# A change to a kernel

A Trainium2 kernel in raw Bass. Each change is traced through the code before it is run; then its result is given, and at the end why.

## The inputs

The reference program's inputs, by name, type and shape:

~~~text
x: float32 [16, 128, 128]
cond_1024: float32 [16, 128]
L0_cond_Wx: float32 [128, 512]
L0_cond_Wh: float32 [128, 512]
L0_cond_b: float32 [512]
L0_attn_W_theta: float32 [32, 128]
L0_attn_W_phi: float32 [32, 128]
L0_attn_W_g: float32 [128, 128]
L0_cond2_Wx: float32 [128, 512]
L0_cond2_Wh: float32 [128, 512]
L0_cond2_b: float32 [512]
L0_ffn_W1: float32 [128, 512]
L0_ffn_b1: float32 [512]
L0_ffn_W2: float32 [512, 128]
L0_ffn_b2: float32 [128]
~~~

## The kernel

This version passes the check below. Parts that the changes do not touch are left out, as marked.

~~~python
import math
from contextlib import ExitStack
import concourse.bass as bass
from concourse import mybir
def build(nc, x, cond, l1_wx, l1_wh, l1_b, w_theta, w_phi, w_g,
          l2_wx, l2_wh, l2_b, f_w1, f_b1, f_w2, f_b2, out):
    f32 = mybir.dt.float32
    bf16 = mybir.dt.bfloat16
    f16 = mybir.dt.float16
    ALU = mybir.AluOpType
    ACT = mybir.ActivationFunctionType
    NB, T, D = x.shape
    H = D
    LAT = w_theta.shape[0]
    P = 128
    CH = P // NB
# ... lines 17 to 22 left out
    GI, GF, GO, GG = range(4)
    SEEDED = [GG, GI, GO]
    SC_OUT = 1.0 / math.sqrt(D)
    Z_UNIT = 2.0 ** 10
# ... lines 27 to 30 left out
    with ctx:
        def sb(name, shape, dt=f32):
            return ctx.enter_context(nc.sbuf_tensor(name, shape, dt))
        def ps(name):
            return ctx.enter_context(nc.psum_tensor(name, [P, 512], f32))
        def sem(name):
            return ctx.enter_context(nc.semaphore(name))
        x_rows = sb("x_rows", [P, 2, D])
        xT = sb("xT", [P, NCH + 1, P])
        x2T = sb("x2T", [P, NCH + 1, P])
        xin = sb("xin", [P, 2, P])
        xres = sb("xres", [P, 2, P])
        ident = sb("ident", [P, P])
# ... lines 44 to 54 stand in the diff
        w_inv = sb("w_inv", [P, 1])
        units = sb("units", [P, 2])
        exponent = sb("exponent", [P, 1], i32)
        scale = [sb(f"scale{n}", [P, 4]) for n in (1, 2)]
        unit_fill = [sb(f"unit_fill{n}", [P, NB]) for n in (1, 2)]
        ogate_h = sb("ogate_h", [P, NB])
        seeds = [sb(f"seeds{n}", [P, 3, P]) for n in (1, 2)]
        wh_parts = [sb(f"wh_parts{n}", [P, 2, 4 * H], f16) for n in (1, 2)]
        wh_rest = sb("wh_rest", [P, 4 * H])
        whf = [sb(f"whf{n}", [P, H]) for n in (1, 2)]
# ... lines 65 to 71 left out
        fgate = sb("fgate", [P, NB])
        ogate = sb("ogate", [P, NB])
        scan = sb("scan", [P, 4 * NB])
        h_hi = sb("h_hi", [P, STEPS, NB], f16)
        h_lo = sb("h_lo", [P, STEPS, NB], f16)
        warm = sb("warm", [P, 1])
        warm_w = sb("warm_w", [P, P], bf16)
        zeros = sb("zeros", [P, 2 * P], bf16)
        ring = sb("ring", [P, STEPS, NB])
        hist = sb("hist", [P, 2, P])
        hist_late = sb("hist_late", [P, NB, T - STEPS])
        rows = sb("rows", [P, 2, 2 * D])
        rows_t = sb("rows_t", [P, NB, 2 * D])
# ... lines 85 to 87 left out
        batch_of = sb("batch_of", [NB, P])
        same_batch = sb("same_batch", [P, 2 * P])
        scores = sb("scores", [P, 2 * P])
        p_batch = sb("p_batch", [P, NB, D])
        relu = sb("relu", [P, NJ, P])
        y_sb = sb("y_sb", [P, 2, D])
        fbank = [ps("fbank0"), ps("fbank1")]
        gbank, ibank, cell = ps("gbank"), ps("ibank"), ps("cell")
        bankU, bankV, bankY = ps("bankU"), ps("bankV"), ps("bankY")
        c_scan, tanhc = cell[:, 0:2 * NB], cell[:, 2 * NB:3 * NB]
        c_psum = c_scan.rearrange("p (b k) -> p b k", k=2)[:, :, 1]
        scan_mul, scan_add = scan[:, 0:2 * NB], scan[:, 2 * NB:4 * NB]
# ... lines 100 to 102 left out
        def shared_cols(p, g):
            if g == GO:
                return bankV[:, (2 + p) * P:(3 + p) * P]
            return (gbank if g == GG else ibank)[:, p * P:(p + 1) * P]
        ident_ready = sem("ident_ready")
        weights2_loaded = sem("weights2_loaded")
        cond_loaded = sem("cond_loaded")
        rows_loaded = [sem("rows_loaded0"), sem("rows_loaded1")]
        x_transposed = sem("x_transposed")
# ... lines 112 to 125 stand in the diff
        f_ready = [sem("f_ready1"), sem("f_ready2")]
        g_ready = [sem("g_ready1"), sem("g_ready2")]
        i_ready = [sem("i_ready1"), sem("i_ready2")]
        o_ready = [sem("o_ready1"), sem("o_ready2")]
        f_done = [sem("f_done1"), sem("f_done2")]
        scan_inputs = [sem("scan_inputs1"), sem("scan_inputs2")]
        h_inputs = [sem("h_inputs1"), sem("h_inputs2")]
        scale_made = [sem("scale_made1"), sem("scale_made2")]
        top_ready = [sem("top_ready1"), sem("top_ready2")]
        wh2_loaded = sem("wh2_loaded")
        units_set = sem("units_set")
        ring_cleared = sem("ring_cleared")
        o_done = [sem("o_done1"), sem("o_done2")]
# ... lines 139 to 142 left out
        parts_ready = [sem("parts_ready1"), sem("parts_ready2")]
# ... lines 144 to 173 left out
        def gate_cols(g):
            return slice(g * H, (g + 1) * H)
# ... lines 176 to 178 left out
            return scale[layer][:, 0:1]
        def w_unit(layer):
            return scale[layer][:, 1:2]
        def h_back(layer):
            return scale[layer][:, 2:3]
        def pair_back(layer):
# ... lines 185 to 205 stand in the diff
            def move_rows(c, slot):
                sp.wait_ge(rows_kept, c + 3 + (c == NCH - 1))
                sp.dma_start(rows_t[c * CH:(c + 1) * CH, :, :], rows[:, slot, :]).then_inc(rows_moved[slot], 16)
            for c in range(NCH):
                if c < NCH - 1:
                    sp.wait_ge(x_transposed, c + 1)
                    sp.dma_start(x_rows[:, c % 2, :], x_ctb[min(c + 2, NCH - 1)]).then_inc(rows_loaded[c % 2], 16)
# ... lines 213 to 215 left out
            sp.sem_inc(y_stored[0], 16)
            sp.sem_inc(y_stored[1], 32)
            for slot in range(2):
                sp.sem_inc(xres_loaded[slot], 16)
                sp.sem_inc(xin_loaded[slot], 16)
            sp.wait_ge(x2_done, NB // 2)
            def bring(i, half):
                c = i * 2 + half
                sp.wait_ge(y_ready, c)
                sp.dma_start(xres[:, half:half + 1, :], x2T[:, bass.ds(c, 1), :]).then_inc(xres_loaded[half], 16)
                sp.wait_ge(x2_projected, c)
                sp.dma_start(xin[:, 1 - half:2 - half, :], x2T[:, bass.ds(c + 1, 1), :]
                             ).then_inc(xin_loaded[1 - half], 16)
            def store(c, slot, count):
                sp.wait_ge(y_copied, count + 1)
                sp.dma_start(out_tb[c], y_sb[:, slot, :]).then_inc(y_stored[slot], 16)
            sp.dma_start(xres[:, 1, :], x2T[:, 1, :]).then_inc(xres_loaded[1], 16)
            store(0, 0, 2)
            with sp.Fori(1, ITER) as i:
                bring(i, 0)
                c1 = sp.snap(i * 2 - 1)
                sp.wait_ge(y_copied, c1 + 3)
                sp.dma_start(out_tb[bass.ds(c1, 1)].rearrange("o t b d -> (o t) b d"), y_sb[:, 1, :]
                             ).then_inc(y_stored[1], 16)
                bring(i, 1)
                c2 = sp.snap(i * 2)
                sp.wait_ge(y_copied, c2 + 3)
                sp.dma_start(out_tb[bass.ds(c2, 1)].rearrange("o t b d -> (o t) b d"), y_sb[:, 0, :]
                             ).then_inc(y_stored[0], 16)
            store(NCH - 1, 1, NCH + 1)
            for slot in range(2):
# ... lines 247 to 252 stand in the diff
                                    pattern=[[-1, P]], channel_multiplier=1).then_inc(ident_ready, 1)
            nc.gpsimd.memset(wtp[:], 0.0).then_inc(wtp_cleared, 1)
            pool.wait_ge(wtp_cleared, 1)
# ... lines 256 to 264 stand in the diff
            pool.dma_start(w2[:], f_w2.rearrange("(j p) d -> p j d", p=P)).then_inc(weights2_loaded, 16)
            pool.dma_start(b1[:], f_b1.rearrange("(j p) -> p j", p=P),
                           allow_slow_non_contiguous=True).then_inc(weights2_loaded, 16)
            pool.dma_start(b2[:], f_b2.unsqueeze(0).broadcast_to([P, D])).then_inc(weights2_loaded, 16)
            nc.gpsimd.memset(x2T[:, NCH, :], 0.0).then_inc(set2_ready, 1)
            nc.gpsimd.memset(rows[:, 0, :], 0.0).then_inc(rows_cleared, 1)
        UP_BANKS = [bankU, gbank, fbank[0], cell]
        @block.tensor
        def _(pe):
            def gate_out(p, g):
                return fbank[p][:, 0:P] if g == GF else shared_cols(p, g)
# ... lines 276 to 282 stand in the diff
                                        start=False, stop=False, skip_group_check=True)
            warm_four = warm_w[:].unsqueeze(1).broadcast_to([P, 4, P])
            warm_three = warm_w[:].unsqueeze(1).broadcast_to([P, 3, P])
            def keep_warm(n):
                for k in range(n):
                    nc.tensor.matmul(fbank[k % 2][:, :], warm_w[:], warm_four, start=True, stop=True)
            def fill(p, n):
                for _ in range(n):
                    nc.tensor.matmul(fbank[1 - p][:, P:4 * P], warm_w[:], warm_three, start=False, stop=True,
                                     skip_group_check=True)
            def initial(layer, g):
                return nc.tensor.matmul(step_out(0, 0, g), wh[layer][:, gate_cols(g)], h0[:], start=False,
                                        stop=True, skip_group_check=True)
            def top_product(layer, out, made=2):
                pe.wait_ge(scale_made[layer], made)
                nc.tensor.matmul(out, ones[:], w_diag[:], start=True, stop=True).then_inc(top_ready[layer], 1)
            def step(layer, s, count, o_parts=None, after_seeds={}, x2_read=None):
                p, t = s // CH, s % CH
                def passes(h, g, parts):
                    if h is h_hi and 0 in parts and g in after_seeds:
                        pe.wait_ge(seeded, after_seeds[g])
                    for part in parts:
                        last = nc.tensor.matmul(step_out(p, t, g), wh_parts[layer][:, part, gate_cols(g)],
                                                h[:, (s - 1) % STEPS, :],
                                                start=False, stop=True, skip_group_check=True)
                    return last
                pe.wait_ge(h_ready[layer], count)
                nc.tensor.matmul(step_out(p, t, GF), whf[layer][:], ring[:, (s - 1) % STEPS, :],
                                 start=False, stop=True, skip_group_check=True).then_inc(f_ready[layer], 1)
                pe.wait_ge(hi_ready[layer], count)
                passes(h_hi, GG, (0, 1))
                passes(h_hi, GI, (0,))
                pe.wait_ge(lo_ready[layer], count)
                passes(h_lo, GG, (0, 1)).then_inc(g_ready[layer], 1)
                passes(h_hi, GI, (1,))
                passes(h_lo, GI, (0, 1)).then_inc(i_ready[layer], 1)
                if o_parts:
                    pe.wait_ge(parts_ready[layer], o_parts)
                if x2_read:
                    pe.wait_ge(x2_first, x2_read)
                passes(h_hi, GO, (0, 1))
# ... lines 324 to 353 stand in the diff
            pe.wait_ge(attn_w_loaded, 48)
            nc.tensor.matmul(bankY[:, 0:P], wtp[:, 1, :], wtp[:, 0, :], start=True, stop=True)
            nc.tensor.matmul(bankY[:, 2 * P:3 * P], wtp[:, 0, :], wtp[:, 1, :], start=True, stop=True)
            nc.tensor.transpose(bankY[:, P:2 * P], wg_rows[:], ident[:])
            pe.wait_ge(batch_ready, 1)
            nc.tensor.matmul(bankY[:, 3 * P:4 * P], batch_of[:], batch_of[:], start=True, stop=True
# ... lines 360 to 364 left out
            def score_products(c0, keys, q0, n):
                return nc.tensor.matmul(bankY[:, 2 * P + c0:2 * P + c0 + n], keys, queries[:, q0:q0 + n],
                                        start=True, stop=True)
            def early_attention(values, c0, q0, n):
                return nc.tensor.matmul(bankV[:, q0:q0 + n], values, scores[:, c0:c0 + n],
                                        start=False, stop=True, skip_group_check=True)
            def rhs(i, p):
                return xT[:, bass.ds(i * 2 + (p + 1), 1), :].rearrange("p c n -> p (c n)")
            def beside1(i, s, first=False, last=False):
                p, t = s // CH, s % CH
                if t == 0:
                    pe.wait_ge(rows_loaded[1 - p], i * 16 + 16 * (p + 1))
                    nc.tensor.transpose(bankU[:, 0:P], x_rows[:, 1 - p, :], ident[:]).then_inc(x_transposed, 1)
                if s == 2 and first:
# ... lines 379 to 384 stand in the diff
                    if first and s == 0:
                        pe.wait_ge(scale_made[0], 3)
                    bias_gate(int(last), 1 - p, GF)
                if t == 2:
                    pe.wait_ge(xT_kept, i * 2 + (p + 2))
                    nc.tensor.matmul(bankU[:, 0:2 * P], proj_at[:], first_two, start=True, stop=True
                                     ).then_inc(queries_ready, 1)
                if t == 4:
                    pe.wait_ge(queries_kept, i * 2 + (p + 1))
                    pe.wait_ge(rows_kept, i * 2 + (p + 2))
                    score_products(0, ring[:, CH * (1 - p):CH * (2 - p), :].rearrange("p t b -> p (t b)"), 0, 2 * P
                                   ).then_inc(scores_ready, 1)
# ... lines 397 to 406 stand in the diff
                if last:
                    fill(p, {2: 1, 3: 1, 4: 1}.get(t, 0))
                    due = {3: (GG,), 5: (GI,), 7: (GO,)}
                elif first and p == 0:
                    due = {3: (GG,), 4: (GI,), 5: (GO,)}
                else:
                    due = {3: (GG, GI), 4: (GO,)}
                for g in due.get(t, ()):
                    pe.wait_ge(seeded, t - 2 if first and p == 0 else i * 6 + (3 * p + 3))
                    pe.wait_ge(o_done[0], i * STEPS + (s + 1))
                    if last:
                        initial(1, g)
                    else:
                        project_gate(0, 1 - p, g, rhs(i, p))
                if first and s < 3:
                    pe.wait_ge(o_done[0], s + 1)
                    bias_gate(0, 1, SEEDED[s]).then_inc(bias_spread, 1)
                if t == 6:
                    pe.wait_ge(scores_kept, i * 2 + (p + 1))
                    pe.wait_ge(o_done[0], i * STEPS + (s + 1))
                    early_attention(rows[:, p, D:2 * D], 0, 0, 2 * P)
            def seeds_before(c, t):
# ... lines 429 to 435 stand in the diff
                         {SEEDED[s - 3]: s - 2} if 3 <= s <= 5 else {})
# ... lines 437 to 444 stand in the diff
                    beside1(i, s)
            for s in range(STEPS):
                if s == CH - 1:
                    pe.wait_ge(set2_ready, SET2)
                step(0, s, (ITER - 1) * STEPS + s, after_seeds=seeds_before(NCH - 2 + s // CH, s % CH))
                beside1(ITER - 1, s, last=s >= CH)
# ... lines 451 to 453 left out
            nc.tensor.matmul(bankU[:, D:2 * D], last_keys, proj[:, 1, :], start=True, stop=True
                             ).then_inc(rows_ready, 1)
            nc.tensor.matmul(fbank[1][:, 0:D], last_keys, proj[:, 0, :], start=True, stop=True).then_inc(rows_ready, 1)
            fill(1, 1)
# ... lines 458 to 461 left out
            bias_gate(1, 1, GF)
            fill(1, 1)
            pe.wait_ge(x2_first, 1)
            project_gate(1, 0, GG, x2T[:, 0, :]).then_inc(g_ready[1], 1)
            project_gate(1, 0, GI, x2T[:, 0, :]).then_inc(i_ready[1], 1)
            project_gate(1, 0, GO, x2T[:, 0, :]).then_inc(o_ready[1], 1)
            project_gate(1, 0, GF, x2T[:, 0, :]).then_inc(f_ready[1], 1)
            pe.sem_inc(x2_projected, 1)
            pe.wait_ge(parts_ready[1], PARTS[1])
            def outer_pair(q):
                if q >= 1:
                    pe.wait_ge(p_kept, q)
                for k in range(2):
                    last = nc.tensor.matmul(bankU[:, P * k:P * k + P],
# ... lines 476 to 479 left out
            def attend_pair(q):
# ... lines 481 to 483 left out
                for k in range(2):
                    last = nc.tensor.matmul(bankY[:, LATE * k:LATE * k + LATE],
# ... lines 486 to 488 left out
            def ffn_up(half, j, bank=bankU):
# ... lines 490 to 493 left out
            def ffn_down(j):
                return nc.tensor.matmul(bankY[:, 0:D], relu[:, j, :], w2[:, j, :], start=False, stop=(j == NJ - 1))
            def residual(x2):
                return nc.tensor.matmul(bankY[:, 0:D], x2, ident[:], start=True, stop=False)
            for s in range(STEPS):
                if s > 0:
                    step(1, s, s, x2_read=2 if s == 2 else None,
                         after_seeds={2: {GG: 3 * NCH + 1, GI: 3 * NCH + 2}, 3: {GO: 3 * NCH + 3},
                                      12: {GG: 3 * NCH + 4, GI: 3 * NCH + 5}, 13: {GO: 3 * NCH + 6}}.get(s, {}))
                if s == 0:
                    nc.tensor.matmul(bankU[:, 0:D], hist[:, 0, :], proj[:, 1, :], start=True, stop=True
# ... lines 505 to 507 left out
                if s == 1:
                    pe.wait_ge(rows0_kept, 1)
                    pe.wait_ge(scores_kept, NCH + 2)
                    fill(0, 2)
# ... lines 512 to 517 left out
                if 2 <= s < 2 + NB // 2:
# ... lines 519 to 521 left out
                if 4 <= s < 4 + NB // 2:
                    attend_pair(s - 4)
                if s in (10, 11, 12):
                    if s == 10:
                        pe.wait_ge(p_kept, NB // 2)
# ... lines 527 to 530 left out
                if s == 13:
                    bias_gate(1, 0, GF)
                    project_gate(1, 0, GF, x2T[:, 2, :])
                fill(s // CH, {2: 1, 12: 1, 13: 1, 14: 1, 15: 2}.get(s, 0))
                if s in (2, 3):
                    for g in ((GG,), (GI, GO))[s - 2]:
# ... lines 537 to 541 left out
                if s == 12:
                    pe.wait_ge(x2_done, NB // 2)
                    pe.wait_ge(seeded, 3 * NCH + 5)
                    pe.wait_ge(o_done[1], 13)
                    project_gate(1, 0, GG, x2T[:, 2, :])
                    project_gate(1, 0, GI, x2T[:, 2, :])
                if s == 13:
                    pe.wait_ge(seeded, 3 * NCH + 6)
                    pe.wait_ge(o_done[1], 14)
                    project_gate(1, 0, GO, x2T[:, 2, :]).then_inc(x2_projected, 1)
# ... lines 552 to 560 left out
            with pe.Fori(1, ITER) as i:
                for s in range(STEPS):
# ... lines 563 to 582 left out
                    if t == 5:
                        pe.wait_ge(relu_done, c * 4 + 3)
                        ffn_down(2)
                        fill(p, FILL2[t])
# ... lines 587 to 590 left out
                    if t == 2:
                        bias_gate(1, 1 - p, GF)
                        project_gate(1, 1 - p, GF, xin[:, 1 - p, :])
                    if t != 5:
                        fill(p, FILL2[t])
                    if t in (3, 6, 7):
                        pe.wait_ge(seeded, c * 3 + (3 * NCH + {3: 1, 6: 2, 7: 3}[t]))
                        pe.wait_ge(o_done[1], i * STEPS + (s + 1))
                        last = project_gate(1, 1 - p, {3: GG, 6: GI, 7: GO}[t], xin[:, 1 - p, :])
# ... lines 600 to 611 left out
                    pe.wait_ge(relu_done, 4 * NCH + 1 + j // 2)
                else:
                    pe.wait_ge(relu_act_done, 1 + j // 2)
                last = ffn_down(j)
            last.then_inc(y_ready, 1)
        @block.scalar
# ... lines 618 to 631 stand in the diff
                    act.wait_ge(scale_made[0], SCALED)
                    nc.scalar.mul(proj[:, 0, :], bankY[:, 0:P], pair_back(0))
                    nc.scalar.mul(proj[:, 1, :], bankY[:, P:2 * P], h_back(0))
                else:
                    nc.scalar.mul(proj_at[:], bankY[:, 2 * P:3 * P], pair_back(0)).then_inc(rows_kept, 1)
            def set_layer2(s):
                if s == 4:
                    act.wait_ge(weights2_loaded, 96)
                    nc.scalar.mul(wx[1][:, 0:2 * H], wx[1][:, 0:2 * H], Z_UNIT).then_inc(set2_ready, 1)
# ... lines 641 to 648 stand in the diff
                    nc.scalar.mul(whf[1][:], wh[1][:, gate_cols(GF)], w_unit(1)).then_inc(parts_ready[1], 1)
                if s == 15:
                    nc.scalar.mul(w1[:], w1[:], h_back(1)).then_inc(set2_ready, 1)
            def step(layer, s, n, first=False, opening=False):
                p, t = s // CH, s % CH
                n1 = n + 1
                if opening:
                    act.sem_inc(f_done[layer], 1)
                else:
                    act.wait_ge(f_ready[layer], n1)
                    nc.scalar.activation(fgate[:], fbank[p][:, NB * t:NB * t + NB],
# ... lines 660 to 672 stand in the diff
                act.wait_ge(c_ready[layer], n1)
                nc.scalar.activation(tanhc, c_psum, ACT.Tanh).then_inc(h_inputs[layer], 1)
            def keep_rows(slot, i, c, bank=bankY):
                act.wait_ge(rows_moved[slot], i * 16 + 16)
                act.wait_ge(rows_ready, c + 1)
                nc.scalar.copy(rows[:, slot, :], bank[:, 0:2 * D]).then_inc(rows_kept, 1)
# ... lines 679 to 684 left out
            def beside1(i, s, first=False, last=False):
                p, t = s // CH, s % CH
                if first and s == 6:
                    act.wait_ge(bias_spread, 6)
                    nc.scalar.copy(seeds[1][:].rearrange("p k n -> p (k n)"), bankU[:, 0:3 * P]
                                   ).then_inc(seeds2_kept, 1)
                if t < 2 and not (first and s < 2):
                    seed(int(last), p, ((0, 1), (2,))[t])
                if t == 1:
                    c = at(act, i * 2 + (p + 1))
                    act.wait_ge(x_transposed, i * 2 + (p + 2))
                    nc.scalar.mul(xT[:, bass.ds(c, 1), :].rearrange("p c n -> p (c n)"),
                                  bankU[:, 0:P], Z_UNIT).then_inc(xT_kept, 1)
                if t == 2 and s == 2 and first:
                    act.wait_ge(rows_cleared, 1)
                    nc.scalar.copy(same_batch[:].rearrange("p (c n) -> p c n", c=2),
                                   bankY[:, 3 * P:4 * P].unsqueeze(1).broadcast_to([P, 2, P])).then_inc(rows_kept, 1)
                elif t == 2:
                    keep_rows(p, i, i * 2 + p)
                if t == 3:
                    act.wait_ge(queries_ready, i * 2 + (p + 1))
                    nc.scalar.copy(queries[:], bankU[:, 0:2 * P]).then_inc(queries_kept, 1)
                if first and 2 <= s <= 4:
                    keep_seeds(s - 2)
            for s in range(STEPS):
                step(0, s, s, first=s == 0, opening=s == 0)
                beside1(0, s, first=True)
# ... lines 712 to 723 left out
            nc.scalar.copy(rows[:, 0, D:2 * D], bankU[:, D:2 * D]).then_inc(rows_kept, 1)
            act.wait_ge(rows_ready, NCH + 2)
            nc.scalar.copy(rows[:, 0, 0:D], fbank[1][:, 0:D]).then_inc(rows_kept, 1)
            for s in range(STEPS):
                step(1, s, s, opening=s == 0)
                if s == 0:
                    act.wait_ge(rows0_ready, 1)
                    nc.scalar.copy(rows0[:], bankU[:, 0:D]).then_inc(rows0_kept, 1)
                seed(1, s // CH, {1: (0, 1), 2: (2,), 11: (0, 1), 12: (2,)}.get(s, ()))
                if 2 <= s < 2 + NB // 2:
                    q = s - 2
                    act.wait_ge(outer_ready, q + 1)
                    nc.scalar.copy(p_batch[:, 2 * q:2 * q + 2, :].rearrange("p a n -> p (a n)"),
                                   bankU[:, 0:2 * D]).then_inc(p_kept, 1)
# ... lines 738 to 740 left out
                    if s % CH < 3:
                        seed(1, s // CH, (s % CH,))
            for j in (1, 3):
                act.wait_ge(hidden_ready, NCH + 1 + j)
                nc.scalar.activation(relu[:, j, :], UP_BANKS[j][:, P * j:P * j + P], ACT.Relu,
                                     bias=b1[:, j:j + 1]).then_inc(relu_act_done, 1)
# ... lines 747 to 753 stand in the diff
            nc.vector.memset(hist[:, 0:2, :], 0.0).then_inc(ring_cleared, 1)
            nc.vector.memset(units[:, 0:1], 0.5 * W_LOW * 2.0 ** 5).then_inc(units_set, 1)
            nc.vector.memset(units[:, 1:2], 0.5 * W_LOW * 2.0 ** -5).then_inc(units_set, 1)
            nc.vector.memset(exponent[:], EXPONENT).then_inc(units_set, 1)
            dve.wait_ge(ident_ready, 2)
            nc.vector.tensor_copy(batch_of[:].rearrange("p (t b) -> p t b", b=NB),
                                  ident[0:NB, 0:NB].unsqueeze(1).broadcast_to([NB, CH, NB])).then_inc(batch_ready, 1)
            nc.vector.memset(scan[:], 0.0).then_inc(scan_inputs[0], 1)
            def most_of(out, cols, layer, loaded):
                dve.wait_ge(loaded, 16)
                nc.vector.tensor_reduce(out, wh[layer][:, cols], axis=mybir.AxisListType.X, op=ALU.max,
                                        apply_absolute_value=True).then_inc(scale_made[layer], 1)
            def spread_most(layer, made):
                dve.wait_ge(scale_made[layer], made)
                nc.vector.tensor_scalar(w_diag[:], ident[:], w_most[layer][:], 1.0 / Z_UNIT, ALU.mult,
                                        ALU.mult).then_inc(scale_made[layer], 1)
            def top_of(layer, top):
                dve.wait_ge(top_ready[layer], 1)
                nc.vector.tensor_reduce(w_top[:], top, axis=mybir.AxisListType.X, op=ALU.max
                                        ).then_inc(scale_made[layer], 1)
            def power_of(layer, made):
                dve.wait_ge(scale_made[layer], made)
                nc.vector.tensor_tensor(out=w_pow[:].bitcast(i32), in0=w_top[:].bitcast(i32), in1=exponent[:],
                                        op=ALU.bitwise_and).then_inc(scale_made[layer], 1)
                dve.wait_ge(scale_made[layer], made + 1)
                nc.vector.tensor_scalar(w_pow[:], w_pow[:], W_LOW, W_HIGH, ALU.max, ALU.min
                                        ).then_inc(scale_made[layer], 1)
            def inverse_of(layer, made):
                dve.wait_ge(scale_made[layer], made)
                nc.vector.tensor_tensor(out=w_inv[:].bitcast(i32), in0=w_pow[:].bitcast(i32), in1=exponent[:],
                                        op=ALU.bitwise_xor).then_inc(scale_made[layer], 1)
            def units_of(layer, made):
                nc.vector.tensor_scalar(scale[layer][:, 0:1], w_pow[:], 2.0 ** 5 / W_LOW, None,
                                        ALU.mult).then_inc(scale_made[layer], 1)
                dve.wait_ge(scale_made[layer], made)
                nc.vector.tensor_scalar(scale[layer][:, 1:3], units[:], w_inv[:], None,
                                        ALU.mult).then_inc(scale_made[layer], 1)
            def fills_of(layer, made):
                dve.wait_ge(scale_made[layer], made)
                nc.vector.tensor_scalar(unit_fill[layer][:], ones[:, 0:NB], h_unit(layer), 1.0 / Z_UNIT,
                                        ALU.mult, ALU.mult).then_inc(scale_made[layer], 1)
                nc.vector.tensor_scalar(scale[layer][:, 3:4], h_back(layer), h_back(layer), SC_OUT,
                                        ALU.mult, ALU.mult).then_inc(scale_made[layer], 1)
            dve.wait_ge(units_set, 3)
            most_of(w_most[0][:], slice(0, 4 * H), 0, wh1_loaded)
            spread_most(0, 1)
            top_of(0, fbank[1][:, 0:P])
            power_of(0, 3)
            inverse_of(0, 5)
            units_of(0, 6)
# ... lines 804 to 811 stand in the diff
                    dve.wait_ge(f_done[layer], n1)
                    nc.vector.tensor_tensor(out=fc_slots, in0=fgate[:], in1=c_psum,
                                            op=ALU.mult).then_inc(scan_inputs[layer], 1)
                dve.wait_ge(scan_inputs[layer], n * 3 + 3)
# ... lines 816 to 822 stand in the diff
                dve.wait_ge(h_inputs[layer], n * 2 + 2)
                nc.vector.tensor_tensor(out=ring[:, s, :], in0=tanhc, in1=ogate_h[:],
                                        op=ALU.mult).then_inc(h_ready[layer], 1)
                nc.vector.tensor_tensor(out=h_hi[:, s, :], in0=tanhc, in1=ogate_h[:],
                                        op=ALU.mult).then_inc(hi_ready[layer], 1)
                dve.wait_ge(hi_ready[layer], n1)
# ... lines 829 to 835 stand in the diff
            def early_x2(c):
                dve.wait_ge(early_attn_ready, c + 1)
                nc.vector.scalar_tensor_tensor(out=x2T[:, c, :], in0=xT[:, c, :], scalar=1.0 / Z_UNIT,
                                               in1=bankV[:, P * c:P * c + P], op0=ALU.mult, op1=ALU.add
                                               ).then_inc(x2_first, 1)
            def beside1(i, s):
# ... lines 842 to 845 left out
                if t == CH - 1:
                    kept = ring[:, CH * p:CH * p + CH, :]
                    if isinstance(i, int):
                        out = hist[:, p, :].rearrange("p (t b) -> p t b", b=NB)
                    else:
                        out = hist_late[:, :, bass.ds(i * STEPS + (p * CH - STEPS), CH)].rearrange("p b t -> p t b")
                    nc.vector.tensor_copy(out, kept).then_inc(hist_done, 1)
            def rest_of_second(cols):
                dve.wait_ge(parts_ready[1], 2)
                nc.vector.tensor_tensor(out=wh_parts[1][:, 1, cols], in0=wh_rest[:, cols], in1=wh_parts[1][:, 0, cols],
                                        op=ALU.subtract).then_inc(parts_ready[1], 1)
# ... lines 857 to 881 stand in the diff
                    rest_of_second(slice(2 * H, 4 * H))
            with dve.Fori(1, ITER) as i:
                for s in range(STEPS):
                    step(0, s, i * STEPS + s)
                    beside1(i, s)
            dve.wait_ge(scores_ready, NCH + 1)
            keep_scores(P)
# ... lines 889 to 895 stand in the diff
                                               in0=late(xT)[:, 2 * q:2 * q + 2], scalar=1.0 / Z_UNIT,
                                               in1=bankY[:, 0:2 * (T - STEPS)].rearrange(
                                                   "p (b c t) -> p b c t", b=2, t=CH),
                                               op0=ALU.mult, op1=ALU.add).then_inc(x2_done, 1)
            def late(tile):
                return tile[:, 2:NCH, :].rearrange("p c (t b) -> p b c t", b=NB)
            dve.sem_inc(y_copied, 2)
            dve.sem_inc(relu_done, 4)
            def relu_block(j, bank=bankU):
                nc.vector.tensor_scalar(relu[:, j, :], bank[:, P * j:P * j + P],
                                        b1[:, j:j + 1], 0.0, ALU.add, ALU.max).then_inc(relu_done, 1)
            for s in range(STEPS):
# ... lines 908 to 913 left out
                if 4 <= s < 4 + NB // 2:
# ... lines 915 to 922 left out
                if s == 15:
                    dve.wait_ge(y_stored[0], 16)
                    dve.wait_ge(y_ready, 2)
                    nc.vector.tensor_tensor(out=y_sb[:, 0, :], in0=bankY[:, 0:D], in1=b2[:],
                                            op=ALU.add).then_inc(y_copied, 1)
            with dve.Fori(1, ITER) as i:
                for s in range(STEPS):
# ... lines 930 to 936 left out
                    if t == 6:
                        dve.wait_ge(y_stored[1 - p], i * 16 + 16)
                        dve.wait_ge(y_ready, c + 1)
                        nc.vector.tensor_tensor(out=y_sb[:, 1 - p, :], in0=bankY[:, 0:D], in1=b2[:],
# ... lines 941 to 946 left out
            nc.vector.tensor_tensor(out=y_sb[:, 1, :], in0=bankY[:, 0:D], in1=b2[:], op=ALU.add).then_inc(y_copied, 1)
# ... lines 948 to 965 left out
~~~

## The check

Each version is built for the chip and then run in the instruction-level simulator with its race detector on. The run must end, and the outputs must be finite and agree with the reference within bounds. A version can fail by a data race, a semaphore race, a deadlock, NaN or inf, wrong values, a read of memory that it has not written, or a refusal by the build. The simulator fills memory that was never written with NaN and refuses most reads of bytes that still belong to an earlier tile. The race detector takes semaphore waits and drains, with what follows from them, as order. Queue order serves between TensorE's matmuls and transposes, except in the row-tile case below; on another engine it does not order a compute instruction's write after an earlier compute instruction's read, whatever the distance. It also counts as data races, when nothing orders them, two engines on one PSUM bank and 32-partition quadrant, reads included; two matmuls from different row tiles of one tiling mode into one bank and quadrant; and two Pool instructions in which different Q7 cores both read or both write the same 16 partitions, the cores being counted from each operand's start partition. A wait on an engine's compute instruction covers its earlier compute instructions. Most reads of SBUF or PSUM bytes last written under another tensor's name are refused, padding included.

## Change 1, to the kernel above

~~~diff
--- before.py
+++ after.py
@@ -44,11 +44,11 @@
         ones = sb("ones", [P, P])
         wx = [sb(f"wx{n}", [P, 4 * H]) for n in (1, 2)]
         wh = [sb(f"wh{n}", [P, 4 * H]) for n in (1, 2)]
-        bias = [sb(f"bias{n}", [P, 4 * H]) for n in (1, 2)]
+        bias = [sb(f"bias{n}", [1, 4 * H]) for n in (1, 2)]
         cond_rows = sb("cond_rows", [NB, H])
         h0 = sb("h0", [P, NB])
         w_most = [sb(f"w_most{n}", [P, 1]) for n in (1, 2)]
-        w_halves = sb("w_halves", [P, 2])
+        w_quarters = sb("w_quarters", [P, 4])
         w_diag = sb("w_diag", [P, P])
         w_top = sb("w_top", [P, 1])
         w_pow = sb("w_pow", [P, 1])
@@ -112,14 +112,13 @@
         xT_kept = sem("xT_kept")
         cond_transposed = sem("cond_transposed")
         wtp_cleared = sem("wtp_cleared")
-        bias1_cleared = sem("bias1_cleared")
+        high_ready = sem("high_ready")
         attn_w_loaded = sem("attn_w_loaded")
         proj_ready = sem("proj_ready")
         consts_ready = sem("consts_ready")
         wx1_loaded = sem("wx1_loaded")
         wh1_loaded = sem("wh1_loaded")
         bias1_loaded = sem("bias1_loaded")
-        bias2_cleared = sem("bias2_cleared")
         set2_ready = sem("set2_ready")
         h0_kept = sem("h0_kept")
         rows_kept = sem("rows_kept")
@@ -185,21 +184,20 @@
             return scale[layer][:, 3:4]
         def part(layer, which, g):
             return wh_parts[layer][:, which, gate_cols(g)]
-        def rest_of_first(g):
+        def rest_of_first(dve, g):
+            dve.wait_ge(high_ready, {GG: 1, GI: 2, GO: 3}[g])
             nc.vector.scalar_tensor_tensor(out=part(0, 1, g), in0=wh[0][:, gate_cols(g)], scalar=w_unit(0),
                                            in1=part(0, 0, g), op0=ALU.mult, op1=ALU.subtract
                                            ).then_inc(parts_ready[0], 1)
-        PARTS = [2 + 3, 3 + 2]
+        PARTS = [1 + 3, 3 + 2]
         SCALED = 10
         SET2 = 1 + 2 + 1
         def at(eng, value):
             return value if isinstance(value, int) else eng.snap(value)
         @block.sync
         def _(sp):
+            sp.dma_start(bias[0][:], l1_b.unsqueeze(0)).then_inc(bias1_loaded, 16)
             sp.dma_start(x_rows[:, 0, :], x_ctb[0]).then_inc(rows_loaded[0], 16)
-            sp.dma_start(cond_rows[:], cond).then_inc(cond_loaded, 16)
-            sp.wait_ge(bias1_cleared, 1)
-            sp.dma_start(bias[0][0:1, :], l1_b.unsqueeze(0)).then_inc(bias1_loaded, 16)
             sp.dma_start(x_rows[:, 1, :], x_ctb[1]).then_inc(rows_loaded[1], 16)
             sp.sem_inc(rows_moved[0], 32)
             sp.sem_inc(rows_moved[1], 16)
@@ -247,6 +245,7 @@
                 sp.wait_ge(y_stored[slot], 16 * (NCH // 2 + 1 + slot))
         @block.gpsimd
         def _(pool):
+            pool.dma_start(cond_rows[:], cond).then_inc(cond_loaded, 16)
             nc.gpsimd.memset(ident[:], 0.0).then_inc(ident_ready, 1)
             pool.wait_ge(ident_ready, 1)
             nc.gpsimd.affine_select(out=ident[:], in_=ident[:], compare_op=ALU.not_equal, fill=1.0, base=0,
@@ -256,9 +255,7 @@
             pool.dma_start(wtp[0:LAT, 0, :], w_theta).then_inc(attn_w_loaded, 16)
             pool.dma_start(wtp[0:LAT, 1, :], w_phi).then_inc(attn_w_loaded, 16)
             pool.dma_start(wg_rows[:], w_g).then_inc(attn_w_loaded, 16)
-            nc.gpsimd.memset(bias[1][:], 0.0).then_inc(bias2_cleared, 1)
-            pool.wait_ge(bias2_cleared, 1)
-            pool.dma_start(bias[1][0:1, :], l2_b.unsqueeze(0)).then_inc(weights2_loaded, 16)
+            pool.dma_start(bias[1][:], l2_b.unsqueeze(0)).then_inc(weights2_loaded, 16)
             pool.dma_start(wx[1][:], l2_wx).then_inc(weights2_loaded, 16)
             pool.dma_start(wh[1][:], l2_wh).then_inc(wh2_loaded, 16)
             pool.dma_start(w1[:], f_w1).then_inc(weights2_loaded, 16)
@@ -276,7 +273,7 @@
             def step_out(p, t, g):
                 return gate_out(p, g)[:, NB * t:NB * t + NB]
             def bias_gate(layer, p, g, start=False):
-                return nc.tensor.matmul(gate_out(p, g), bias[layer][:, gate_cols(g)], ones[:],
+                return nc.tensor.matmul(gate_out(p, g), bias[layer][:, gate_cols(g)], ones[0:1, :],
                                         start=start or g == GF, stop=False, skip_group_check=True)
             def project_gate(layer, p, g, tile):
                 return nc.tensor.matmul(gate_out(p, g), wx[layer][:, gate_cols(g)], tile,
@@ -324,30 +321,28 @@
                 passes(h_lo, GO, (0, 1)).then_inc(o_ready[layer], 1)
             first_two = hist[:, 0:2, :].rearrange("p c n -> p (c n)")
             pe.wait_ge(consts_ready, 1)
-            keep_warm(7)
-            fill(0, 1)
+            keep_warm(4)
+            pe.wait_ge(consts_ready, 2)
+            nc.tensor.matmul(bankV[:, :], zeros[:, 0:P], warm_four, start=True, stop=True, skip_group_check=True)
+            pe.wait_ge(bias1_loaded, 16)
+            bias_gate(0, 0, GO)
             pe.wait_ge(ident_ready, 2)
+            pe.wait_ge(cond_loaded, 16)
+            nc.tensor.transpose(bankY[:, 0:NB], cond_rows[:], ident[0:NB, 0:NB]).then_inc(cond_transposed, 1)
+            bias_gate(0, 0, GG, start=True)
+            bias_gate(0, 0, GI, start=True)
             pe.wait_ge(rows_loaded[0], 16)
             nc.tensor.transpose(bankU[:, 0:P], x_rows[:, 0, :], ident[:]).then_inc(x_transposed, 1)
-            fill(0, 1)
-            pe.wait_ge(cond_loaded, 16)
-            nc.tensor.transpose(bankY[:, 0:NB], cond_rows[:], ident[0:NB, 0:NB]).then_inc(cond_transposed, 1)
-            pe.wait_ge(consts_ready, 2)
-            pe.wait_ge(bias1_loaded, 16)
-            bias_gate(0, 0, GG, start=True)
+            top_product(0, fbank[1][:, 0:P])
             pe.wait_ge(wh1_loaded, 16)
             pe.wait_ge(h0_kept, 1)
-            bias_gate(0, 0, GI, start=True)
+            initial(0, GG)
             initial(0, GI)
-            top_product(0, fbank[1][:, 0:P])
-            initial(0, GG)
+            initial(0, GO)
             pe.wait_ge(xT_kept, 1)
             pe.wait_ge(wx1_loaded, 16)
             project_gate(0, 0, GG, xT[:, 0, :]).then_inc(g_ready[0], 1)
             project_gate(0, 0, GI, xT[:, 0, :]).then_inc(i_ready[0], 1)
-            nc.tensor.matmul(bankV[:, :], zeros[:, 0:P], warm_four, start=True, stop=True, skip_group_check=True)
-            bias_gate(0, 0, GO)
-            initial(0, GO)
             project_gate(0, 0, GO, xT[:, 0, :]).then_inc(o_ready[0], 1)
             bias_gate(0, 0, GF)
             project_gate(0, 0, GF, xT[:, 0, :]).then_inc(f_ready[0], 1)
@@ -379,6 +374,8 @@
                     pe.wait_ge(rows_kept, 1)
                     pe.sem_inc(rows_ready, 1)
                 if t == 0 and not (first and s == 0):
+                    if first:
+                        pe.wait_ge(scale_made[1], 7)
                     pe.wait_ge(rows_kept, i * 2 + (p + 1))
                     row_products(1 - p, bankY)
                 if t == 0:
@@ -397,10 +394,9 @@
                 if t == 2 and not last:
                     project_gate(0, 1 - p, GF, rhs(i, p))
                 if first and s == 5:
-                    pe.wait_ge(scale_made[1], 5)
                     pe.wait_ge(weights2_loaded, 96)
                     for k, g in enumerate(SEEDED):
-                        nc.tensor.matmul(bankU[:, k * P:(k + 1) * P], bias[1][:, gate_cols(g)], ones[:],
+                        nc.tensor.matmul(bankU[:, k * P:(k + 1) * P], bias[1][:, gate_cols(g)], ones[0:1, :],
                                          start=True, stop=True).then_inc(bias_spread, 1)
                 else:
                     fill(p, FILL1[t])
@@ -429,7 +425,7 @@
                 return {1: {GG: c * 3 + 1, GI: c * 3 + 2}, 2: {GO: c * 3 + 3}}.get(t, {})
             for s in range(STEPS):
                 if s == 1:
-                    pe.wait_ge(parts_ready[0], 4)
+                    pe.wait_ge(parts_ready[0], 3)
                 if s > 0:
                     step(0, s, s, o_parts=PARTS[0] if s == 1 else None,
                          after_seeds=seeds_before(1, s - CH) if s > CH else
@@ -437,8 +433,8 @@
                 if s == 8:
                     pe.wait_ge(seeds2_kept, 1)
                 beside1(0, s, first=True)
-                if s == 4:
-                    top_product(1, bankU[:, 2 * P:3 * P], 4)
+                if s == 7:
+                    top_product(1, bankY[:, 0:P], 6)
             with pe.Fori(1, ITER - 1) as i:
                 for s in range(STEPS):
                     step(0, s, i * STEPS + s, after_seeds=seeds_before(i * 2 + s // CH, s % CH))
@@ -618,14 +614,14 @@
         def _(act):
             act.dma_start(wh[0][:], l1_wh).then_inc(wh1_loaded, 16)
             act.dma_start(wx[0][:], l1_wx).then_inc(wx1_loaded, 16)
-            act.wait_ge(ident_ready, 2)
-            nc.scalar.activation(warm[:], ident[:, 0:1], ACT.Sigmoid)
+            act.wait_ge(consts_ready, 1)
+            nc.scalar.activation(warm[:], warm_w[:, 0:1], ACT.Sigmoid)
+            act.wait_ge(cond_transposed, 1)
+            nc.scalar.mul(h0[:], bankY[:, 0:NB], Z_UNIT).then_inc(h0_kept, 1)
             act.wait_ge(x_transposed, 1)
             nc.scalar.mul(xT[:, 0, :], bankU[:, 0:P], Z_UNIT).then_inc(xT_kept, 1)
-            act.wait_ge(cond_transposed, 1)
-            nc.scalar.mul(h0[:], bankY[:, 0:NB], Z_UNIT).then_inc(h0_kept, 1)
-            def high_parts(layer):
-                nc.scalar.mul(wh_parts[layer][:, 0, :], wh[layer][:], w_unit(layer)).then_inc(parts_ready[layer], 1)
+            def high_of_first(g):
+                nc.scalar.mul(part(0, 0, g), wh[0][:, gate_cols(g)], w_unit(0)).then_inc(high_ready, 1)
             def keep_proj(k):
                 if k == 0:
                     act.wait_ge(proj_ready, 1)
@@ -641,8 +637,8 @@
                 if s == 5:
                     nc.scalar.mul(wx[1][:, 2 * H:4 * H], wx[1][:, 2 * H:4 * H], Z_UNIT).then_inc(set2_ready, 1)
                 if s == 12:
-                    act.wait_ge(scale_made[1], SCALED + 2)
-                    high_parts(1)
+                    act.wait_ge(scale_made[1], SCALED + 4)
+                    nc.scalar.mul(wh_parts[1][:, 0, :], wh[1][:], w_unit(1)).then_inc(parts_ready[1], 1)
                 if s == 13:
                     nc.scalar.mul(wh_rest[:], wh[1][:], w_unit(1)).then_inc(parts_ready[1], 1)
                 if s == 14:
@@ -660,13 +656,16 @@
                                          ACT.Sigmoid, scale=1.0 / Z_UNIT).then_inc(f_done[layer], 1)
                 if first:
                     act.wait_ge(scale_made[0], SCALED - 2)
-                    high_parts(0)
+                    high_of_first(GG)
+                    high_of_first(GI)
                 act.wait_ge(g_ready[layer], n1)
                 nc.scalar.activation(g_slots, shared_cols(p, GG)[:, NB * t:NB * t + NB],
                                      ACT.Tanh, scale=1.0 / Z_UNIT).then_inc(scan_inputs[layer], 1)
                 act.wait_ge(i_ready[layer], n1)
                 nc.scalar.activation(i_slots, shared_cols(p, GI)[:, NB * t:NB * t + NB],
                                      ACT.Sigmoid, scale=1.0 / Z_UNIT).then_inc(scan_inputs[layer], 1)
+                if first:
+                    high_of_first(GO)
                 act.wait_ge(o_ready[layer], n1)
                 nc.scalar.activation(ogate[:], shared_cols(p, GO)[:, NB * t:NB * t + NB],
                                      ACT.Sigmoid, scale=1.0 / Z_UNIT).then_inc(o_done[layer], 1)
@@ -747,7 +746,6 @@
         @block.vector
         def _(dve):
             nc.vector.memset(warm_w[:], 1.0).then_inc(consts_ready, 1)
-            nc.vector.memset(bias[0][:], 0.0).then_inc(bias1_cleared, 1)
             nc.vector.memset(ones[:], Z_UNIT)
             nc.vector.memset(zeros[:], 0.0).then_inc(consts_ready, 1)
             nc.vector.memset(ring[:, CH:STEPS, :], 0.0).then_inc(ring_cleared, 1)
@@ -804,8 +802,7 @@
             fills_of(0, 8)
             nc.vector.tensor_scalar(whf[0][:], wh[0][:, gate_cols(GF)], w_unit(0), None,
                                     ALU.mult).then_inc(parts_ready[0], 1)
-            dve.wait_ge(parts_ready[0], 2)
-            rest_of_first(GG)
+            rest_of_first(dve, GG)
             def step(layer, s, n, first=False, opening=False):
                 n1 = n + 1
                 if not opening:
@@ -816,7 +813,7 @@
                 nc.vector.tensor_tensor_scan(out=c_scan, data0=scan_mul, data1=scan_add, initial=0.0,
                                              op0=ALU.mult, op1=ALU.add).then_inc(c_ready[layer], 1)
                 if first:
-                    rest_of_first(GI)
+                    rest_of_first(dve, GI)
                 dve.wait_ge(o_done[layer], n1)
                 nc.vector.tensor_tensor(out=ogate_h[:], in0=ogate[:], in1=unit_fill[layer][:],
                                         op=ALU.mult).then_inc(h_inputs[layer], 1)
@@ -829,7 +826,7 @@
                 nc.vector.tensor_tensor(out=h_lo[:, s, :], in0=ring[:, s, :], in1=h_hi[:, s, :],
                                         op=ALU.subtract).then_inc(lo_ready[layer], 1)
                 if first:
-                    rest_of_first(GO)
+                    rest_of_first(dve, GO)
             def keep_scores(n):
                 nc.vector.tensor_tensor(out=scores[:, 0:n], in0=bankY[:, 2 * P:2 * P + n], in1=same_batch[:, 0:n],
                                         op=ALU.mult).then_inc(scores_kept, 1)
@@ -857,25 +854,23 @@
             for s in range(STEPS):
                 step(0, s, s, first=s == 0, opening=s == 0)
                 beside1(0, s)
-                if s == 1:
-                    most_of(w_halves[:, 0:1], slice(0, 2 * H), 1, wh2_loaded)
-                if s == 2:
-                    most_of(w_halves[:, 1:2], slice(2 * H, 4 * H), 1, wh2_loaded)
-                if s == 3:
-                    dve.wait_ge(scale_made[1], 2)
-                    nc.vector.tensor_reduce(w_most[1][:], w_halves[:], axis=mybir.AxisListType.X, op=ALU.max
+                if 2 <= s < 6:
+                    most_of(w_quarters[:, s - 2:s - 1], gate_cols(s - 2), 1, wh2_loaded)
+                if s == 6:
+                    dve.wait_ge(scale_made[1], 4)
+                    nc.vector.tensor_reduce(w_most[1][:], w_quarters[:], axis=mybir.AxisListType.X, op=ALU.max
                                             ).then_inc(scale_made[1], 1)
-                    spread_most(1, 3)
-                if s == 4:
-                    top_of(1, bankU[:, 2 * P:3 * P])
-                if s == 6:
-                    power_of(1, 5)
+                    spread_most(1, 5)
                 if s == 7:
-                    inverse_of(1, 7)
+                    top_of(1, bankY[:, 0:P])
                 if s == 8:
-                    units_of(1, 8)
+                    power_of(1, 7)
                 if s == 9:
-                    fills_of(1, 10)
+                    inverse_of(1, 9)
+                if s == 10:
+                    units_of(1, 10)
+                if s == 11:
+                    fills_of(1, 12)
                 if s == 14:
                     rest_of_second(slice(0, H))
                 if s == 15:
@@ -889,7 +884,7 @@
             dve.wait_ge(lo_ready[0], T)
             nc.vector.memset(fc_slots, 0.0).then_inc(scan_inputs[1], 1)
             early_x2(0)
-            dve.wait_ge(scale_made[1], SCALED + 2)
+            dve.wait_ge(scale_made[1], SCALED + 4)
             def late_x2(q):
                 dve.wait_ge(late_attn_ready, q + 1)
                 nc.vector.scalar_tensor_tensor(out=late(x2T)[:, 2 * q:2 * q + 2],
~~~

### Trace

**Step 1. The hunks in order.**
- `bias` becomes `[1, 4*H]`, and `w_halves` [P,2] becomes `w_quarters` [P,4].
- Semaphores: `bias1_cleared` and `bias2_cleared` go, `high_ready` comes.
- `rest_of_first(dve, g)` waits on `high_ready`, and `PARTS[0]` goes from 5 to 4.
- SP loads `bias[0]` first. The `cond_rows` load moves to Pool. Both bias clears go.
- `bias_gate` and the bias spread use `ones[0:1, :]`.
- PE prologue: 4 warm matmuls, an early bankV zero matmul, and biases, transposes, `top_product` and initials in a new order.
- PE beside1: `scale_made[1] >= 7` before `row_products` at s=8; the old `>= 5` before the bias spread goes. The `parts_ready[0]` wait becomes 3. Layer 2's `top_product` moves from s=4/bankU to s=7/bankY[:,0:P].
- ACT: warm from `warm_w`, h0 before xT, high parts per gate, `SCALED + 4`.
- DVE: the bias memset goes, quarters at s=2..5, and the later scale work is spread over s=6..11.

**Step 2. One-row bias.** Does every contraction row have written data? `bias[0][:]` is filled whole by the DMA from `l1_b.unsqueeze(0)`, and `bias_gate(0, 0, GO)` stands after `bias1_loaded, 16`. `ones[0:1, :]` is written before the zeros memset on DVE. `consts_ready, 2` is the zeros increment, and a wait on it covers the earlier memset. The lhsT is [1,128] and the rhs is [1,128], both starting at partition 0, so the shapes agree at K=1. The dropped rows were zeros and added nothing.

**Step 3. Row tiles.** Can K=1 and K=128 matmuls into one bank count as different row tiles of one mode? Every short matmul here (K=1, `cond_rows` with K=NB, `batch_of`) starts at partition 0, so no two use distinct row positions. The K=128 ones use the whole array, which is another mode. Queue order covers the accumulation.

**Step 4. Load counts.** `weights2_loaded` still gets bias, wx, w1, w2, b1 and b2: 6 × 16 = 96, matching `wait_ge(weights2_loaded, 96)`. `cond_loaded` gets one 16 from Pool, and PE waits 16 before its transpose. Neither DMA needs an earlier clear, because each fills its tensor.

**Step 5. PSUM bits in the prologue.** The bankV zero matmul (`start=True`, 512 columns) sets every bit over zeros. GO bias then adds at columns 256..383, followed by initial and projection. gbank and ibank begin with `start=True`. fbank[0] and fbank[1] each get two warm matmuls, so the columns that later fills use have been written. `top_product(0, fbank[1][:, 0:P])` starts fresh. DVE reads that bank in `top_of(0)`. PE's next printed fbank[1] write at s=0 is behind `pe.wait_ge(scale_made[0], 3)`, which is the increment of that read. The lines between the prologue and beside1 that are left out cannot be checked.

**Step 6. Prologue cycle?** PE now blocks in `top_product` on `scale_made[0] >= 2`. DVE reaches 2 after `units_set`, `ident_ready` 2 and `wh1_loaded`, none of which comes from PE. ACT takes `cond_transposed` and then `x_transposed`; PE issues them in that order, both before it blocks. PE then waits for `h0_kept` and `xT_kept`, which ACT gives before its own `scale_made[0] >= 8`. The chain ends. `h0_kept` also closes ACT's bankY read before PE's attention-weight products there, and `xT_kept, 1` closes the bankU read.

**Step 7. ACT's dropped ident wait.** The warm sigmoid reads `warm_w[:, 0:1]`, written by the memset whose increment is `consts_ready` 1. The later inputs come through PE semaphores.

**Step 8. Layer 1 scale and parts.** The `scale_made[0]` values are: most 1, spread 2, top 3, power 4 and 5, inverse 6, units 7 and 8, fills 9 and 10. ACT waits `SCALED - 2` = 8, so `w_unit(0)` is present. ACT then makes GG (`high_ready` 1), GI (2) and, after the input gate, GO (3). DVE waits 1, 2 and 3 respectively. `parts_ready[0]` now comes from DVE alone: whf 1, GG 2, GI 3, GO 4. PE waits 3 before step 1, covering `whf`, GG and GI, and 4 before the GO passes. ACT's high halves reach PE through DVE's `high_ready` waits. The GF slice of `wh_parts[0]` is now unwritten, but `passes` is called only for GG, GI and GO, while the forget gate uses `whf`.

**Step 9. Can that stage stall?** ACT makes GG and GI before `g_ready`, and GO before `o_ready`. DVE's scan needs ACT's g and i results, its GI remainder comes before `o_done`, and its GO remainder follows `h_lo`. PE's step 1 needs DVE's step 0 only. No loop forms.

**Step 10. Layer 2 counts.** s=2,3,4,5 fill quarter columns 0..3 from `gate_cols(0..3)`: 1..4. s=6: wait 4, reduce 5, `spread_most(1, 5)` gives 6. s=7: top 7. s=8: `power_of(1, 7)` gives 8 and 9. s=9: `inverse_of(1, 9)` gives 10. s=10: units 11 and 12. s=11: `fills_of(1, 12)` gives 13 and 14. `SCALED + 4` = 14 matches. PE's `top_product(..., 6)` matches the spread. The shared `w_diag` was last read by PE for layer 1, and DVE waited `top_ready[0]`. The layer 1 reads of `w_top`, `w_pow` and `w_inv` are covered by the waits up to 8.

**Step 11. bankY at s=7.** Who else is on that bank? DVE's score read is closed by PE's `scores_kept >= 1` at t=6. ACT's projection and same-batch reads are closed by `rows_kept >= 2` at s=4; the same-batch copy carries one increment and `proj_at` the other. PE's next bankY write is `row_products` at s=8, behind `scale_made[1] >= 7`, `top_of`'s own increment. `step(0, 8)` before it does not write bankY. ACT's `keep_rows` at s=10 waits `rows_ready` 2: PE's `sem_inc` gave 1, and the s=8 products are expected to give 2. No live data sits in columns 0..127 at s=7.

**Step 12. Deadlock around s=7?** DVE's `top_of` waits for PE's product after PE's beside1(0, 7). PE has no printed wait at t=7 on DVE work past step 7, and the product wants only `scale_made[1]` 6 from s=6. PE's step 8 needs `h_ready` 8, issued before `top_of`. It closes.

**Step 13. bankU without the old wait.** At s=5 PE writes three bias products. The last bankU reader is ACT's queries copy, closed by `queries_kept` at t=4; DVE no longer reads that bank here. ACT reads the products after `bias_spread` 6 = 3 + 3, and PE waits `seeds2_kept` before its s=8 transpose.

**Step 14. Weighing.** No fault was found. The riskiest new access is DVE's `top_of(1, bankY[:, 0:P])` against `row_products`, closed by `pe.wait_ge(scale_made[1], 7)`. Remaining risk lies in lines left out and in the handling of K=1 matmuls mixed with full ones. The version is forecast to pass.

Verdict before the run: it passes the check (chance of passing: 87 in 100).

### Result

The version failed with a data race.

~~~text
RaceCondition: Single-core race (core 0)
READ(unit_fill1) without proper synchronization with prior op WRITE(unit_fill1) which is DVE instruction #19, but this READ is only synchronized with DVE instructions through #18.
Prior Instruction I-3241 : DVE TensorScalarPtr wait:S[scale_made1]>=8 out=[dt.float32@unit_fill1_set:[[16, 128], [1, 16]]] in=[dt.float32@ones_set:[[128, 128], [1, 16]], dt.float32@scale1_set:[[4, 128], [1, 1]], 0.0009765625] op0=AluOpType.mult reverse0=False op1=AluOpType.mult reverse1=False apply_transpose=False is_tensor_scalar_addr=False is_scalar_tensor_tensor=False is_tensor_tensor_scan=False negate_second_output=False  update:S[scale_made1]++1
Current Instruction I-3251 : DVE TensorTensor wait:S[o_done1]>=1 out=[dt.float32@ogate_h_set:[[16, 128], [1, 16]]] in=[dt.float32@ogate_set:[[16, 128], [1, 16]], dt.float32@unit_fill1_set:[[16, 128], [1, 16]]] op=AluOpType.mult  update:S[h_inputs1]++1
~~~

## Trying a fix

The message says that I-3251, the `ogate_h` product of `step(0, 0)`, reads `unit_fill1`, while its waits reach only DVE instruction #18. The write, I-3241 in `fills_of(0, 8)`, is #19: its wait `scale_made1 >= 8` covers #18, and its own increment makes 9. The reader's `o_done1 >= 1` leads through ACT to `SCALED - 2` = 8 only, and `high_ready` carries no more. Before the change `dve.wait_ge(parts_ready[0], 2)` counted ACT's high part and DVE's `whf[0]`, which follows `fills_of`, so it covered #19. The change deleted that wait. A repair must make DVE wait for its own fill. `scale_made[0] >= SCALED`, 10, before the first `step` does so without tying ACT to the fills. Layer 2 already waits for `SCALED + 4`.

~~~diff
--- before.py
+++ after.py
@@ -804,4 +804,5 @@
                                     ALU.mult).then_inc(parts_ready[0], 1)
             rest_of_first(dve, GG)
+            dve.wait_ge(scale_made[0], SCALED)
             def step(layer, s, n, first=False, opening=False):
                 n1 = n + 1
~~~

Increments 9 and 10 of `scale_made[0]` come from the two writes of `fills_of(0, 8)`, both issued earlier on DVE, so the new wait ends and puts the `unit_fill1` write before the read in `step`. No later increment of that semaphore is printed, so no count races with it, and no memory is added. The remaining risk is a second fault that the early stop hid, around `bankY` at s=7 or in left-out lines. Chance of passing: 86 in 100.

The patched version passed the check.

The run confirms that a DVE wait before the first `step` closes the fault and that no second one shows; the patched version was not run on a chip. The patch cures the fault for the check. At `SCALED`, 10, it also waits for `scale[0][:, 3:4]`, one increment past the fill. No part of the change is given up, and layer 2 needs no mending.

## Why change 1 failed

The rule, from the check: between compute instructions of one engine, queue order serves only between TensorE's matmuls and transposes, and not for two matmuls from different row tiles of one tiling mode into one bank and quadrant, so a DVE read of a DVE write needs a semaphore wait or a drain, or an order that follows from them.

The Trainium skill's VectorE page measured stale same-engine reads, which one intervening DVE op removed. Here several stand between, among them the scan and `rest_of_first` ops, so a chip is likely unharmed (not run).

On a chip. Only the checker objects to this; by the code and the pages no harm to the result on a chip follows (not run).

The trace in hindsight. Step 8 missed the fault, though its counts hold. It counted "fills 9 and 10" and noted that ACT waits 8, but asked only whether `w_unit(0)` was present and not who reads `unit_fill[0]`. It also passed over the removed line `dve.wait_ge(parts_ready[0], 2)`, checking the new `parts_ready[0]` totals only for PE. Following `in1=unit_fill[layer][:]` back through `o_done` and ACT's queue would have shown the gap. Step 9 walked the same stage for stalls only, so it could not find this.

Step 14 placed the remaining risk in left-out lines and in the K=1 matmuls, but the fault stood in printed DVE and ACT lines.

To carry over. When a wait is removed or replaced, list every earlier access that it ordered, those of the waiting engine itself included, and check that the waits that remain still order each one before the later accesses that conflict with it.
